# A change to a kernel

A Trainium2 kernel in raw Bass. Each change is traced through the code before it is run; then its result is given, and at the end why.

## The inputs

From the reference program:

~~~python
kernel_name = 'mk_adaln_ffn_d4_seqx_r8_ae2f1e'
~~~

The reference program's inputs, by name, type and shape:

~~~text
x: float32 [128, 32, 512]
cond_128: float32 [128, 128]
fside_S_0: float32 [32]
L0_cond_W0: float32 [128, 128]
L0_cond_b0: float32 [128]
L0_cond_W1: float32 [128, 128]
L0_cond_b1: float32 [128]
L0_cond_W2: float32 [128, 8]
L0_cond_b2: float32 [8]
L0_cond_weight: float32 [8, 32, 32, 1]
L0_cond_bias_k: float32 [8, 32]
L0_ffn_W_base: float32 [512, 512]
L0_ffn_b_base: float32 [512]
L0_ffn_W_gate: float32 [8, 512]
L0_ffn_A: float32 [8, 16, 512]
L0_ffn_B: float32 [8, 512, 16]
L1_cond_weight: float32 [32, 8, 9]
L1_cond_c_weight: float32 [32, 128]
L1_ffn_W_base: float32 [512, 512]
L1_ffn_b_base: float32 [512]
L1_ffn_W_router: float32 [8, 512]
L1_ffn_A_stack: float32 [8, 16, 512]
L1_ffn_B_stack: float32 [8, 512, 16]
L2_cond_W0: float32 [128, 128]
L2_cond_b0: float32 [128]
L2_cond_W1: float32 [128, 128]
L2_cond_b1: float32 [128]
L2_cond_W2: float32 [128, 8]
L2_cond_b2: float32 [8]
L2_cond_weight: float32 [8, 32, 32, 1]
L2_cond_bias_k: float32 [8, 32]
L2_ffn_rmsnorm_weight: float32 [512]
L2_ffn_Wg: float32 [1376, 512]
L2_ffn_Wu: float32 [1376, 512]
L2_ffn_Wd: float32 [512, 1376]
L3_cond_W0: float32 [128, 128]
L3_cond_b0: float32 [128]
L3_cond_W1: float32 [128, 128]
L3_cond_b1: float32 [128]
L3_cond_W2: float32 [128, 8]
L3_cond_b2: float32 [8]
L3_cond_weight: float32 [8, 32, 32, 1]
L3_cond_bias_k: float32 [8, 32]
L3_ffn_base_W: float32 [512, 512]
L3_ffn_base_b: float32 [512]
L3_ffn_router_W: float32 [15, 512]
L3_ffn_router_b: float32 [15]
L3_ffn_A: float32 [8, 16, 512]
L3_ffn_B: float32 [8, 512, 16]
L3_ffn_expert_map: int32 [15]
~~~

## The kernel

This version passes the check below. Parts that the changes do not touch are left out, as marked.

~~~python
import concourse.bass as bass
from concourse import mybir
from contextlib import ExitStack
P = 128
SAMPLES, CH, H = 128, 32, 512
ROWS = SAMPLES * CH
TILES = ROWS // P
SPT = P // CH
KH = H // P
EXPERTS, RANK = 8, 16
ER = EXPERTS * RANK
ROUTED = 15
INNER = 1376
ICH = 344
NCH = INNER // ICH
IK = (INNER + P - 1) // P
ILAST = INNER - (IK - 1) * P
PH = 4
NJ = H // PH
TAPS = 9
MAGIC = 12582912.0
QMAX = 127.0
NLOG = {0: EXPERTS, 1: EXPERTS, 3: ROUTED}
PADLOG = {0: 8, 1: 8, 3: 16}
NW = {l: H + ER + PADLOG[l] for l in (0, 1, 3)}
SCALING = {0: 1.0, 1: 2.0, 3: 2.0}
MLPS = (0, 2, 3)
MLPW = 2 * P + EXPERTS + 2
# ... lines 29 to 35 stand in the diff
        self.base, self.off, self.par, self.known = base, off, off % 2, known or {}
        self.at = base + off if isinstance(base, int) else self.value(1, 0)
    def value(self, mult, add):
        key = (mult, mult * self.off + add)
        if key in self.known:
            return self.known[key]
        return self.base * mult + key[1]
# ... lines 43 to 46 left out
def after(eng, sem, tile, per=1, step=None):
# ... lines 48 to 57 left out
    for sem, tile in uses:
# ... lines 59 to 62 left out
def build(nc, d):
    fp32, bf16, fp32r = mybir.dt.float32, mybir.dt.bfloat16, mybir.dt.float32r
    i32, u32 = mybir.dt.int32, mybir.dt.uint32
    ALU, ACT, AX = mybir.AluOpType, mybir.ActivationFunctionType, mybir.AxisListType
    ctx = ExitStack()
    with ctx:
        def sb(name, shape, dt=fp32):
            return ctx.enter_context(nc.sbuf_tensor(name, shape, dt))
        def sem(name):
            return ctx.enter_context(nc.semaphore(name))
        agg_dram = {l: nc.dram_tensor(f"agg{l}", (TILES, P, CH), fp32, kind="Internal").ap() for l in MLPS}
# ... lines 74 to 80 left out
        wgu = sb("wgu", [P, KH, 2 * INNER], bf16)
        wd = sb("wd", [P, IK, H], bf16)
        wgu_s = sb("wgu_s", [P, 2 * INNER])
        wd_s = sb("wd_s", [P, H])
        bias = {l: sb(f"bias{l}", [P, H]) for l in (0, 1, 3)}
# ... lines 86 to 88 left out
        ident = sb("ident", [P, P])
# ... lines 90 to 92 left out
        map_i, map_f = sb("map_i", [P, ROUTED], i32), sb("map_f", [P, ROUTED])
        member = sb("member", [P, EXPERTS, ROUTED])
        neg_half = sb("neg_half", [P, 1])
        x0, x1, x2 = ([sb(f"x{n}_{b}", [P, H]) for b in range(2)] for n in range(3))
# ... lines 97 to 111 left out
        cw = sb("cw", [P, H])
        q_t = sb("q_t", [P, KH, P], bf16)
        q2_t = sb("q2_t", [P, IK, P], bf16)
# ... lines 115 to 125 left out
        picked = sb("picked", [P, EXPERTS, ROUTED])
# ... lines 127 to 131 left out
        s1 = [sb(f"s1_{b}", [P, 1]) for b in range(2)]
        s2 = [sb(f"s2_{b}", [P, 1]) for b in range(2)]
        bias_col = {l: [sb(f"bias_col{l}_{b}", [P, 1]) for b in range(2)] for l in MLPS}
# ... lines 135 to 146 stand in the diff
        def part(width, parts=P):
            taken[0] += width
            return early[0:parts, taken[0] - width:taken[0]]
        mlp = part(3 * MLPW).rearrange("p (m n) -> p m n", m=3)
        cond_t, ctx_w, ctx_b = part(P), part(P), sb("ctx_b", [P, 1])
        mix = [part(H, EXPERTS) for _ in range(6)]
        att_t = part(3 * P, EXPERTS).rearrange("p (m n) -> p m n", m=3)
        bias_rows = part(3 * P, TILES).rearrange("p (m n) -> p m n", m=3)
        assert taken[0] <= KH * INNER
        mixb = sb("mixb", [8, 3, CH])
        b2row = sb("b2row", [P, 3, EXPERTS])
        h1, h2 = x0[1][:, 0:3 * P], xt[:, :, :, :].rearrange("p a b c -> p (a b c)")[:, 0:3 * P]
# ... lines 159 to 166 stand in the diff
        hb = bank["HB"]
# ... lines 168 to 175 stand in the diff
        in_x0 = [sem(f"in_x0_{b}") for b in range(2)]
        in_aw = {l: [sem(f"in_aw{l}_{b}") for b in range(2)] for l in MLPS}
# ... lines 178 to 188 stand in the diff
        col_ok = {l: sem(f"col_ok{l}") for l in MLPS}
        c_hi_ok, c_lo_ok, hl_mm, y_done, rt, exp_ok, hw_ok, hwt_mm, hwt_hi_ok, hwt_lo_ok, y_mm, xb_ok, x_ok = (
            {l: sem(f"{n}{l}") for l in (0, 1, 3)} for n in (
                "c_hi", "c_lo", "hl_mm", "y_done", "rt", "exp_ok", "hw_ok", "hwt_mm", "hwt_hi", "hwt_lo", "y_mm",
                "xb_ok", "x_ok"))
        t1_mm, xt_ok, t1b_mm, xp_hi_ok, xp_lo_ok, cv_mm, cz_ok, t1c_mm = (
            sem(n) for n in ("t1_mm", "xt_ok", "t1b_mm", "xp_hi", "xp_lo", "cv_mm", "cz_ok", "t1c_mm"))
        cw_ok, sq_ok, st, rms_ok, tq_mm, qt_ok = (sem(n) for n in ("cw_ok", "sq_ok", "st", "rms_ok", "tq_mm", "qt_ok"))
        am_done, rq = (sem(n) for n in ("am_done", "rq"))
        g_mm, u_mm, g_ok, silu_ok, u_ok, h_ok, am_ok = (
            sem(n) for n in ("g_mm", "u_mm", "g_ok", "silu", "u_ok", "h_ok", "am_ok"))
        st2, r2_ok, tq2_mm, q2t_ok, dn_mm, x3s_ok, x3_ok = (
            sem(n) for n in ("st2", "r2_ok", "tq2_mm", "q2t_ok", "dn_mm", "x3s_ok", "x3_ok"))
        pieces = []
        for l in (0, 1, 3):
            if l == 1:
                pieces.append((d["conv_w"].rearrange("p a n -> p (a n)"),
                               conv_hi[:, :, :].rearrange("p a n -> p (a n)"),
                               conv_lo[:, :, :].rearrange("p a n -> p (a n)"), 3 * P))
            for k in range(KH):
# ... lines 209 to 251 stand in the diff
            sp.dma_start(mlp[:, :, :], d["mlp"]).then_inc(in_mlp, 16)
            sp.dma_start(cond_t[:, :], d["cond_t"]).then_inc(in_cond, 16)
            sp.dma_start(b2row[:, :, :].rearrange("p a b -> p (a b)"),
                         d["b2"].broadcast_to((P, 3 * EXPERTS))).then_inc(in_mlp, 16)
            for n in range(6):
                sp.dma_start(mix[n], d["mix"][:, n // 2, (n % 2) * H:(n % 2 + 1) * H]).then_inc(in_mix, 16)
            sp.dma_start(mixb[:, :, :], d["mix"][:, :, AGG:AGG + CH]).then_inc(in_mix, 16)
            sp.dma_start(ctx_w, d["ctx_w"]).then_inc(in_ctx, 16)
# ... lines 260 to 290 stand in the diff
            def load_next(t):
                if t.live() and not (isinstance(t.at, int) and t.at == 0):
                    after(sp, x_ok[0], t.back(2))
                    sp.dma_start(x0[t.par][:, :], at(d["x"], t, P)).then_inc(in_x0[t.par], 16)
# ... lines 295 to 297 left out
            def store(t):
                if not t.live():
                    return
                after(sp, x_ok[3], t)
                sp.dma_start(at(d["out"], t, P), x3[t.par]).then_inc(out_stored[t.par], 16)
            def step(base, off, known=None):
# ... lines 304 to 341 stand in the diff
                known = {(1, c): sp.snap(i + c) for c in range(-5, 3)}
                known |= {(P, c * P): sp.snap(i * P + c * P) for c in (-4, -3, 1, 2)}
                step(i, 0, known)
# ... lines 345 to 347 left out
            for b in range(2):
                sp.wait_ge(out_stored[b], 16 * (TILES // 2))
        @block.gpsimd
        def _(pool):
            g = nc.gpsimd
            g.memset(ident[:, :], 0.0).then_inc(pool_const, 1)
# ... lines 354 to 411 left out
            def step(base, off):
# ... lines 413 to 415 left out
                add_bias(0, i, x0[i.par][:, :], (hi_ok[0], lo_ok[0]))
# ... lines 417 to 423 left out
                if t3.live():
                    after(pool, x3s_ok, t3)
                    g.tensor_tensor(x3[t3.par], x3[t3.par], x2[t3.par][:, :], ALU.add).then_inc(x3_ok, 1)
                    after(pool, x3_ok, t3)
                    low(3, t3, x3[t3.par], (xs_hi[3][:, :], hi_ok[3]), (xs_lo[3][:, :], lo_ok[3]))
                kernels(2, t2.back(-1))
                x0_low(i.back(-1))
# ... lines 431 to 450 stand in the diff
                step(i, 0)
                step(i, 1)
            for i in range(LAST_LOOP, STEPS):
                step(i - i % 2, i % 2)
        @block.scalar
        def _(act):
# ... lines 457 to 464 stand in the diff
                s.activation(h1[:, m * P:(m + 1) * P], bank["X1"][:, m * P:(m + 1) * P], ACT.Gelu,
                             bias=mlp[:, m, MLPW - 2:MLPW - 1]).then_inc(net_act, 1)
            act.wait_ge(net_mm, 6)
            for m in range(3):
                s.activation(h2[:, m * P:(m + 1) * P], bank["X2"][:, m * P:(m + 1) * P], ACT.Gelu,
                             bias=mlp[:, m, MLPW - 1:MLPW]).then_inc(net_act, 1)
            act.wait_ge(att_dve, 5)
            for m in range(3):
                s.activation(atte[:, m, :], attx[:, m, :], ACT.Exp, accum_out=atts[:, m:m + 1]).then_inc(net_act, 1)
            for n in range(2):
# ... lines 475 to 483 stand in the diff
            for n in range(2, piece_end[0]):
                split_hi(n)
            def x0_high(t):
                if not t.live():
                    return
                landed(act, in_x0, t)
                after(act, cond_mm[0], t.back(1))
                s.activation(xs_hi[0][:, :], x0[t.par][:, :], ACT.Copy).then_inc(hi_ok[0], 1)
            def cond_out(l, t):
# ... lines 493 to 496 left out
                s.activation(c_full[l], bank["X2" if l == 0 else "X3"][:, :], ACT.Identity,
                             bias=bias_col[l][t.par][:, :]).then_inc(cf_ok[l], 1)
# ... lines 499 to 530 left out
            def step(base, off):
# ... lines 532 to 547 left out
                def product_out(k):
                    after(act, tq2_mm, t3, 3, k + 1)
                    after(act, dn_mm, t3.back(1))
                    src = bank["GUG"[k]]
# ... lines 552 to 563 left out
                if t3.live():
                    product_out(2)
                    s.activation(q2_t[0:ILAST, IK - 1, :], bank["G"][0:ILAST, 2 * P:3 * P], ACT.Identity,
                                 bias=-MAGIC).then_inc(q2t_ok, 1)
# ... lines 568 to 573 left out
                if t2.live():
                    after(act, cw_ok, t2)
                    after(act, u_mm, t2.back(1), NCH)
                    s.activation(q_t[:, :, :].rearrange("p a b -> p (a b)"), bank["X1"][:, :], ACT.Square,
                                 bias=bias_col[2][t2.par][:, :], accum_out=ss[:, :]).then_inc(sq_ok, 1)
                x0_high(i.back(-1))
                exps(3, t4)
                if t3.live():
                    after(act, x3_ok, t3)
                    after(act, cond_mm[3], t3.back(1))
                    s.activation(xs_hi[3][:, :], x3[t3.par], ACT.Copy).then_inc(hi_ok[3], 1)
                if t2.live():
                    after(act, tq_mm, t2)
                    after(act, u_mm, t2.back(1), NCH)
                    s.activation(q_t[:, :, :].rearrange("p a b -> p (a b)"), bank["X1"][:, :], ACT.Identity,
                                 bias=-MAGIC).then_inc(qt_ok, 1)
                silu(0, t2)
                hwt_high(3, t4)
                if t1.live():
                    after(act, t1c_mm, t1)
                    after_last(act, (y_done[0], i), (y_done[1], t1.back(1)))
                    s.activation(c_hi[1][:, :, :].rearrange("p r (s c) -> p s r c", s=SPT),
                                 bank["X1"][:, :].rearrange("p (s r c) -> p s r c", s=SPT, r=PH),
                                 ACT.Copy).then_inc(c_hi_ok[1], 1)
                silu(1, t2)
# ... lines 599 to 647 stand in the diff
                step(i, 0)
                step(i, 1)
            for i in range(LAST_LOOP, STEPS):
                step(i - i % 2, i % 2)
        @block.vector
        def _(dve):
            v = nc.vector
# ... lines 655 to 662 stand in the diff
            dve.wait_ge(iota_ok, 2)
            v.tensor_copy(iota[:, :], iota_i[:, :]).then_inc(member_ok, 1)
            dve.wait_ge(in_map, 16)
            v.tensor_copy(map_f[:, :], map_i[:, :]).then_inc(member_ok, 1)
            dve.wait_ge(member_ok, 2)
            v.tensor_tensor(member[:, :, :], map_f[:, None, :].broadcast_to((P, EXPERTS, ROUTED)),
                            iota[:, :, None].broadcast_to((P, EXPERTS, ROUTED)), ALU.is_equal).then_inc(member_ok, 1)
            dve.wait_ge(in_mlp, 32)
            dve.wait_ge(net_mm, 9)
            lgs = bank["X3"][:, 0:3 * EXPERTS].rearrange("p (m e) -> p m e", m=3)
            v.tensor_tensor(att[:, :, :], lgs, b2row[:, :, :], ALU.add).then_inc(att_dve, 1)
            dve.wait_ge(att_dve, 1)
            v.tensor_reduce(attm[:, :], att[:, :, :], axis=AX.X, op=ALU.max).then_inc(att_dve, 1)
            dve.wait_ge(att_dve, 2)
            for m in range(3):
                v.tensor_scalar(attx[:, m, :], att[:, m, :], attm[:, m:m + 1], None,
                                ALU.subtract).then_inc(att_dve, 1)
            dve.wait_ge(net_act, 9)
            v.reciprocal(attr[:, :], atts[:, :]).then_inc(att_dve, 1)
            dve.wait_ge(att_dve, 6)
            for m in range(3):
                v.tensor_scalar(att[:, m, :], atte[:, m, :], attr[:, m:m + 1], None, ALU.mult).then_inc(att_dve, 1)
            dve.wait_ge(net_mm, 12)
            v.tensor_copy(att_t[:, :, :].rearrange("p m n -> p (m n)"), hb[0:8, 0:3 * P]).then_inc(att_dve, 1)
            for n in range(2):
# ... lines 688 to 698 stand in the diff
            v.tensor_copy(cond_bias[:, :, :].rearrange("p m t -> p (m t)"),
                          bank["X3"][:, P:P + 3 * TILES]).then_inc(c2_ok, 1)
            def bias_column(l, t):
# ... lines 702 to 704 left out
                v.tensor_copy(bias_col[l][t.par][:, :],
                              cond_bias[:, MLPS.index(l), bass.ds(t.at, 1)]).then_inc(col_ok[l], 1)
            def c_low(l, t):
# ... lines 708 to 710 left out
                v.tensor_tensor(c_lo[l][:, :, :].rearrange("p a b -> p (a b)"), bank["X2" if l == 0 else "X3"][:, :],
# ... lines 712 to 798 left out
                v.tensor_tensor(gu[:, c % 2, 0, :], bank["G"][:, 0:ICH], wgu_s[:, c * ICH:(c + 1) * ICH],
                                ALU.mult).then_inc(g_ok, 1)
                after(dve, u_mm, t, NCH, c + 1)
                v.tensor_tensor(gu[:, c % 2, 1, :], bank["U"][:, 0:ICH],
                                wgu_s[:, INNER + c * ICH:INNER + (c + 1) * ICH], ALU.mult).then_inc(u_ok, 1)
# ... lines 804 to 809 left out
            def step(base, off):
# ... lines 811 to 837 left out
                if t2.live():
# ... lines 839 to 841 left out
                    v.scalar_tensor_tensor(cw[:, :], bank["X1"][:, :], bias_col[2][t2.par][:, :], rmsw[:, :],
                                           ALU.add, ALU.mult).then_inc(cw_ok, 1)
                    after(dve, cw_ok, t2)
                    v.tensor_reduce(am[:, :], cw[:, :], axis=AX.X, op=ALU.max,
                                    apply_absolute_value=True).then_inc(am_done, 1)
# ... lines 847 to 851 left out
                    v.tensor_tensor(xp_lo[:, :, 1:1 + NJ], bank["X2"][:, :].rearrange("p (s j) -> p s j", s=SPT),
                                    xp_hi[:, :, 1:1 + NJ].bitcast(fp32), ALU.subtract).then_inc(xp_lo_ok, 1)
# ... lines 854 to 869 left out
                    v.scalar_tensor_tensor(x3[t3.par], bank["X3"][:, :], s2[t3.par][:, :], wd_s[:, :], ALU.mult,
                                           ALU.mult).then_inc(x3s_ok, 1)
# ... lines 872 to 884 left out
                if t1.live():
                    after(dve, c_hi_ok[1], t1)
                    v.tensor_tensor(c_lo[1][:, :, :].rearrange("p r (s c) -> p s r c", s=SPT),
                                    bank["X1"][:, :].rearrange("p (s r c) -> p s r c", s=SPT, r=PH),
                                    c_hi[1][:, :, :].rearrange("p r (s c) -> p s r c", s=SPT).bitcast(fp32),
                                    ALU.subtract).then_inc(c_lo_ok[1], 1)
# ... lines 891 to 894 left out
                largest(1, t2)
                gate_up(2, t2)
# ... lines 897 to 947 stand in the diff
            with dve.Fori(FIRST_LOOP, LAST_LOOP, 2) as i:
                step(i, 0)
# ... lines 950 to 953 left out
        def _(pe):
            mm = nc.tensor.matmul
            tr = nc.tensor.transpose
            pe.wait_ge(in_mlp, 32)
            pe.wait_ge(in_cond, 16)
            for m in range(3):
                mm(bank["X1"][:, m * P:(m + 1) * P], mlp[:, m, 0:P], cond_t[:, :], start=True,
                   stop=True).then_inc(net_mm, 1)
            pe.wait_ge(in_ctx, 32)
            mm(bank["YA"][:, 0:P], ctx_w, cond_t[:, :], start=True, stop=True).then_inc(ctx_mm, 1)
            for m in range(3):
                pe.wait_ge(net_act, m + 1)
                mm(bank["X2"][:, m * P:(m + 1) * P], mlp[:, m, P:2 * P], h1[:, m * P:(m + 1) * P], start=True,
                   stop=True).then_inc(net_mm, 1)
            for m in range(3):
                pe.wait_ge(net_act, m + 4)
                mm(bank["X3"][:, m * EXPERTS:(m + 1) * EXPERTS], h2[:, m * P:(m + 1) * P],
                   mlp[:, m, 2 * P:2 * P + EXPERTS], start=True, stop=True).then_inc(net_mm, 1)
            pe.wait_ge(ident_ok, 1)
            for m in range(3):
                pe.wait_ge(att_dve, 7 + m)
                tr(bank["HB"][0:8, m * P:(m + 1) * P], att[:, m, :], ident[:, :]).then_inc(net_mm, 1)
# ... lines 976 to 985 stand in the diff
            for m in range(3):
                last = tr(bank["X3"][:, P + m * TILES:P + (m + 1) * TILES], bias_rows[:, m, :],
                          ident[0:TILES, 0:TILES])
            last.then_inc(c2_mm, 1)
            pe.wait_ge(c2_ok, 1)
            def split_done(n):
                pe.wait_ge(w_hi_ok, n)
                pe.wait_ge(w_lo_ok, n)
# ... lines 994 to 1001 left out
            def turn_cond(l, t, b):
# ... lines 1003 to 1005 left out
                for k in range(KH):
                    last = tr(bank[b][:, k * P:(k + 1) * P], c_full[l][:, k * P:(k + 1) * P], ident[:, :])
                last.then_inc(ct_mm[l], 1)
            def hidden_logits(l, t, free):
# ... lines 1010 to 1014 left out
                for k in range(KH):
                    last = mm3(hb[:, 0:NW[l] - H], c_hi[l][:, k, :], c_lo[l][:, k, :], w_hi[l][:, k, H:],
                               w_lo[l][:, k, H:], k == 0, k == KH - 1)
                last.then_inc(hl_mm[l], 1)
            def base(l, t, free, ks=range(KH)):
# ... lines 1020 to 1023 left out
                for k in ks:
                    last = mm3(ybank[l][:, :], c_hi[l][:, k, :], c_lo[l][:, k, :], w_hi[l][:, k, 0:H],
# ... lines 1026 to 1040 left out
            def turn_product(t, k):
# ... lines 1042 to 1044 left out
                dst = bank["GUG"[k]]
                if k == 2:
                    after(pe, q2t_ok, t, 4, 1)
                for c in range(4 * k, min(4 * k + 4, IK)):
                    w = P if c < IK - 1 else ILAST
                    last = tr(dst[0:w, (c % 4) * P:(c % 4 + 1) * P], hh[:, c * P:c * P + w], ident[:, :])
# ... lines 1051 to 1065 left out
            def step(base_, off):
# ... lines 1067 to 1079 left out
                if t1.live():
                    after(pe, x_ok[0], t1)
                    after_last(pe, (c_lo_ok[0], i), (cz_ok, t2))
                    rows = x1[t1.par][:, :].rearrange("p (j q) -> p q j", q=PH)
                    for q in range(PH):
                        last = tr(bank["X2"][:, q * P:(q + 1) * P], rows[:, q, :], ident[:, :])
# ... lines 1086 to 1088 left out
                if t1.live():
                    after(pe, xt_ok, t1)
                    for s in range(SPT):
                        last = tr(bank["X2"][:, s * NJ:(s + 1) * NJ],
# ... lines 1093 to 1096 left out
                if t3.live():
                    after(pe, q2t_ok, t3, 4)
                    after_last(pe, (c_lo_ok[3], t4), (x3s_ok, t3.back(1)))
                    for c in range(IK):
                        w = P if c < IK - 1 else ILAST
                        last = mm(bank["X3"][:, :], q2_t[0:w, c, :], wd[0:w, c, :], start=(c == 0),
# ... lines 1103 to 1106 left out
                if t1.live():
# ... lines 1108 to 1110 left out
                    for n in range(3):
                        last = mm3(out, conv_hi[:, n, :], conv_lo[:, n, :], xp_hi[:, :, n:n + NJ],
                                   xp_lo[:, :, n:n + NJ], n == 0, n == 2)
                    last.then_inc(cv_mm, 1)
                if t2.live():
                    after(pe, rq, t2)
                    for k in range(KH):
                        last = tr(bank["X1"][:, k * P:(k + 1) * P], cw[:, k * P:(k + 1) * P], ident[:, :])
                    last.then_inc(tq_mm, 1)
# ... lines 1120 to 1122 left out
                if t1.live():
                    after(pe, cz_ok, t1)
                    after_last(pe, (qt_ok, t2), (c_lo_ok[1], t2))
                    for s in range(SPT):
                        last = tr(bank["X1"][:, s * P:(s + 1) * P], cz[:, s * NJ:(s + 1) * NJ], ident[:, :])
                    last.then_inc(t1c_mm, 1)
                base(3, t4, [], rear)
                gate_up(1, t2)
                lora(3, t4)
                hidden_logits(1, t1, [(hwt_lo_ok[3], t4), (hwt_lo_ok[0], i), (hwt_lo_ok[1], t2)])
# ... lines 1133 to 1160 stand in the diff
            for i in range(4, FIRST_LOOP):
                step(i - i % 2, i % 2)
            with pe.Fori(FIRST_LOOP, LAST_LOOP, 2) as i:
# ... lines 1164 to 1167 left out
def kernel(**inputs):
# ... lines 1169 to 1194 left out
    mix = np.stack([np.concatenate([a[f"L{l}_cond_weight"][..., 0].transpose(0, 2, 1).reshape(EXPERTS, AGG),
# ... lines 1196 to 1230 left out
~~~

## The check

Each version is built for the chip and then run in the instruction-level simulator with its race detector on. The run must end, and the outputs must be finite and agree with the reference within bounds. A version can fail by a data race, a semaphore race, a deadlock, NaN or inf, wrong values, a read of memory that it has not written, or a refusal by the build. The simulator fills memory that was never written with NaN and refuses most reads of bytes that still belong to an earlier tile.

## Change 1, to the kernel above

~~~diff
--- before.py
+++ after.py
@@ -29,7 +29,11 @@
 AGG = CH * CH
 FIRST_LOOP, LAST_LOOP = 6, 30
 STEPS = TILES + 4
-GUK = 22
+GUK = (2 * INNER + P - 1) // P
+GU_LAST = 2 * INNER - (GUK - 1) * P
+UNITS = GUK + KH
+QSLOTS = 5
+WSLOTS = 3
 RT, RT3 = 10, 11
 class Tile:
     def __init__(self, base, off, known=None):
@@ -135,12 +139,22 @@
         s1q = [sb(f"s1q_{b}", [P, 1]) for b in range(2)]
         am4, am2, s2r, s2inv = sb("am4", [P, NCH]), sb("am2", [P, 1]), sb("s2r", [P, 1]), sb("s2inv", [P, 1])
         gu = sb("gu", [P, 2, 2, ICH])
-        wslot = [gu[:, b].rearrange("p a n -> p (a n)") for b in range(2)]
+        gu_flat = gu[:, :, :, :].rearrange("p b a n -> p (b a n)")
+        wslot = [gu_flat[:, b * 2 * ICH:(b + 1) * 2 * ICH] for b in range(2)]
+        wslot = [gu_flat[:, b * 2 * ICH:(b + 1) * 2 * ICH] for b in range(2)]
+        wslot.append(q2_t[:, :, :].rearrange("p k n -> p (k n)").bitcast(fp32))
         late = sb("late", [P, INNER + 3 * H])
         hh = late[:, 0:INNER]
         x3 = [late[:, INNER + b * H:INNER + (b + 1) * H] for b in range(2)]
         c3_full = late[:, INNER + 2 * H:INNER + 3 * H]
-        qslot = [late[:, b * INNER:(b + 1) * INNER] for b in range(2)]
+        def unit_slot(u):
+            if u < GUK:
+                b = u % QSLOTS
+                return late[:, b * H:(b + 1) * H], b
+            b = QSLOTS - 2 if (u - GUK) % 2 == 0 else 0
+            return late[:, b * H:b * H + INNER], b
+        mixed = [[late[:, (2 * m + h) * H:(2 * m + h + 1) * H] for h in range(2)] for m in range(2)]
+        mixed.append([late[:, 4 * H:5 * H], x2[0][:, :]])
         c_full = {0: c0_full[:, :], 3: c3_full}
         early = wgu[:, :, :].rearrange("p k n -> p (k n)").bitcast(fp32)
         taken = [0]
@@ -159,8 +173,8 @@
         att, attx, atte = sb("att", [P, 3, EXPERTS]), sb("attx", [P, 3, EXPERTS]), sb("atte", [P, 3, EXPERTS])
         attm, atts, attr = sb("attm", [P, 3]), sb("atts", [P, 3]), sb("attr", [P, 3])
         aggb_sb = sb("aggb_sb", [P, 3, CH])
-        wam, winv = [sb(f"wam{b}", [P, 2]) for b in range(2)], [sb(f"winv{b}", [P, 2]) for b in range(2)]
-        wscale, wscale_t = sb("wscale", [P, GUK + KH]), cw[0:GUK + KH, 0:P]
+        wam, winv, wscale = (sb(n, [P, UNITS]) for n in ("wam", "winv", "wscale"))
+        wscale_t = cw[0:UNITS, 0:P]
         bank = {n: ctx.enter_context(nc.psum_tensor(n, [P, H], fp32))
                 for n in ("X1", "X2", "X3", "G", "U", "HB", "YA", "YB")}
         ybank = {0: bank["YA"], 1: bank["YB"], 3: bank["YA"]}
@@ -168,8 +182,8 @@
         HT = 256
         in_mlp, in_cond, in_ctx, in_mix, in_rows, in_map, in_c2 = (
             sem(n) for n in ("in_mlp", "in_cond", "in_ctx", "in_mix", "in_rows", "in_map", "in_c2"))
-        in_w = [sem(f"in_w{b}") for b in range(2)]
-        in_q = [sem(f"in_q{b}") for b in range(2)]
+        in_w = [sem(f"in_w{b}") for b in range(WSLOTS)]
+        in_q = [sem(f"in_q{b}") for b in range(QSLOTS)]
         in_scales = sem("in_scales")
         agg_out = [sem(f"agg_out{l}") for l in MLPS]
         scales_out, scales_mm, scales_ok = sem("scales_out"), sem("scales_mm"), sem("scales_ok")
@@ -178,11 +192,12 @@
         out_stored = [sem(f"out_stored{b}") for b in range(2)]
         pool_const, ident_ok, blocks_ok, iota_ok, member_ok, pads_ok = (
             sem(n) for n in ("pool_const", "ident_ok", "blocks_ok", "iota_ok", "member_ok", "pads_ok"))
-        net_mm, net_act, att_dve, mix_mm, mix_ev, ctx_mm, ctx_ok, c2_mm, c2_ok = (
-            sem(n) for n in ("net_mm", "net_act", "att_dve", "mix_mm", "mix_ev", "ctx_mm", "ctx_ok", "c2_mm", "c2_ok"))
+        net_mm, net_act, att_dve, mix_mm, ctx_mm, ctx_ok, c2_mm, c2_ok = (
+            sem(n) for n in ("net_mm", "net_act", "att_dve", "mix_mm", "ctx_mm", "ctx_ok", "c2_mm", "c2_ok"))
+        mix_ev = [sem(f"mix_ev{l}") for l in MLPS]
         w_hi_ok, w_lo_ok = sem("w_hi_ok"), sem("w_lo_ok")
-        q_am, q_s, q_max, q_scaled, q_clip, q_mm, q_ev = (
-            sem(n) for n in ("q_am", "q_s", "q_max", "q_scaled", "q_clip", "q_mm", "q_ev"))
+        q_am, q_s, q_max, q_mm, q_ev = (sem(n) for n in ("q_am", "q_s", "q_max", "q_mm", "q_ev"))
+        q_scaled = [sem(n) for n in ("q_scaled_act", "q_scaled_dve")]
         hi_ok, lo_ok, bd_full, bd_hi_ok, bd_lo_ok, cond_mm = (
             {l: sem(f"{n}{l}") for l in MLPS} for n in ("xs_hi", "xs_lo", "bd_full", "bd_hi", "bd_lo", "cond_mm"))
         cf_ok, ct_mm = ({l: sem(f"{n}{l}") for l in (0, 3)} for n in ("cf_ok", "ct_mm"))
@@ -209,43 +224,29 @@
                 pieces.append((d[f"w{l}"][:, k, :], w_hi[l][:, k, :], w_lo[l][:, k, :], NW[l]))
             pieces.append((d[f"b{l}"], b_hi[l][:, :], b_lo[l][:, :], H))
         piece_end = {0: 5, 1: 11, 3: 16}
-        quants = []
-        for j in range(11):
-            n = min(2, 22 - 2 * j)
-            quants.append(("gu", j, n))
-        for j in range(KH):
-            quants.append(("d", j, 1))
-        GU_LAST = 2 * INNER - 21 * P
-        def q_banks(item):
-            kind, j, n = quants[item]
-            out = []
-            if kind == "gu":
-                for a in range(n):
-                    c = 2 * j + a
-                    rows = P if c < 21 else GU_LAST
-                    out.append(([(rows, a * H + k * P, P) for k in range(KH)], ("gu", c, rows)))
-            else:
-                for g in range(3):
-                    ks = range(4 * g, min(4 * g + 4, IK))
-                    out.append(([(P, k * P, P if k < IK - 1 else ILAST) for k in ks], ("d", j, g)))
+        def unit_rows(u):
+            return GU_LAST if u == GUK - 1 else P
+        def unit_turns(u):
+            if u < GUK:
+                return [([(k * P, P) for k in range(KH)], wgu[:, :, u * P:u * P + unit_rows(u)])]
+            j, out = u - GUK, []
+            for g in range(0, IK, 4):
+                ks = range(g, min(g + 4, IK))
+                full = sum(k < IK - 1 for k in ks)
+                out.append(([(k * P, P if k < IK - 1 else ILAST) for k in ks],
+                            wd[:, g:g + full, j * P:(j + 1) * P]))
             return out
-        q_first = []
-        nb = 0
-        for it in range(len(quants)):
-            q_first.append(nb)
-            nb += len(q_banks(it))
-        q_total = nb
+        def unit_load(u):
+            return 16 * sum(unit_slot(v)[1] == unit_slot(u)[1] for v in range(u + 1))
+        turns_before = [0]
+        for u in range(UNITS):
+            turns_before.append(turns_before[-1] + len(unit_turns(u)))
+        QBANKS = ("G", "U", "X3")
+        MIXBANKS = (("G", "U"), ("X1", "X2"), ("YA", "X3"))
         def mm3(out, lh, ll, rh, rl, start, stop, **kw):
             nc.tensor.matmul(out, lh, rh, start=start, stop=False, **kw)
             nc.tensor.matmul(out, lh, rl, start=False, stop=False, **kw)
             return nc.tensor.matmul(out, ll, rh, start=False, stop=stop, **kw)
-        def clip_ranges(it):
-            kind, j, n = quants[it]
-            if kind == "d":
-                return [(P, 0, INNER)]
-            if 2 * j + n == 22:
-                return [(P, 0, H), (GU_LAST, H, 2 * H)]
-            return [(P, 0, n * H)]
         block = ctx.enter_context(nc.Block())
         @block.sync
         def _(sp):
@@ -260,31 +261,32 @@
             sp.dma_start(ctx_b[:, :], d["ctx_b"]).then_inc(in_ctx, 16)
             def piece(n):
                 src, _, _, w = pieces[n]
-                if n >= 2:
-                    sp.wait_ge(w_hi_ok, n - 1)
-                    sp.wait_ge(w_lo_ok, n - 1)
-                sp.dma_start(wslot[n % 2][:, 0:w], src).then_inc(in_w[n % 2], 16)
-            for n in range(2):
+                if n >= WSLOTS:
+                    sp.wait_ge(w_hi_ok, n - WSLOTS + 1)
+                    sp.wait_ge(w_lo_ok, n - WSLOTS + 1)
+                sp.dma_start(wslot[n % WSLOTS][:, 0:w], src).then_inc(in_w[n % WSLOTS], 16)
+            sp.dma_start(map_i[:, :], d["expert_map"].broadcast_to((P, ROUTED))).then_inc(in_map, 16)
+            for n in range(WSLOTS):
                 piece(n)
+            sp.dma_start(x0[0][:, :], d["x"][0:P]).then_inc(in_x0[0], 16)
             for r, (name, dst) in enumerate((("bias0", bias[0]), ("bias1", bias[1]), ("bias3", bias[3]),
                                              ("rmsw", rmsw))):
                 sp.dma_start(dst[:, :], d[name].broadcast_to((P, H))).then_inc(in_rows, 16)
             sp.dma_start(router_b[:, :], d["router_b"].broadcast_to((P, ROUTED))).then_inc(in_rows, 16)
-            sp.dma_start(map_i[:, :], d["expert_map"].broadcast_to((P, ROUTED))).then_inc(in_map, 16)
-            sp.dma_start(x0[0][:, :], d["x"][0:P]).then_inc(in_x0[0], 16)
             for m, l in enumerate(MLPS):
-                sp.wait_ge(mix_ev, 3 * m + 3)
-                sp.dma_start(agg_dram[l].rearrange("t (s i) o -> (t s) (i o)", s=SPT),
-                             qslot[m % 2][:, 0:AGG]).then_inc(agg_out[m], 16)
+                sp.wait_ge(mix_ev[m], 3)
+                for h in range(2):
+                    sp.dma_start(agg_dram[l].rearrange("t (s i) o -> (t s) (i o)", s=SPT)[:, h * H:(h + 1) * H],
+                                 mixed[m][h]).then_inc(agg_out[m], 16)
                 sp.dma_start(aggb_dram[l].rearrange("t (s o) -> (t s) o", s=SPT),
                              aggb_sb[:, m, :]).then_inc(agg_out[m], 16)
-            for n in range(2, piece_end[0]):
+            for n in range(WSLOTS, piece_end[0]):
                 piece(n)
             def params(l, t):
                 if not t.live():
                     return
                 k = MLPS.index(l)
-                sp.wait_ge(agg_out[k], 32)
+                sp.wait_ge(agg_out[k], 48)
                 after(sp, bd_full[l], t.back(2))
                 sp.dma_start(aw[l][t.par][:, :], at(agg_dram[l], t).rearrange("t p o -> (t p) o")).then_inc(
                     in_aw[l][t.par], 16)
@@ -304,38 +306,35 @@
                 i = Tile(base, off, known)
                 load_next(i.back(-1))
                 store(i.back(4))
-            def quant_loads():
-                for it, (kind, j, n) in enumerate(quants):
-                    if it < 2:
-                        for m in range(3):
-                            sp.wait_ge(agg_out[m], 32)
-                    else:
-                        sp.wait_ge(q_mm, q_first[it - 1])
-                    s = qslot[it % 2]
-                    if kind == "d":
-                        sp.dma_start(s[:, :], d["wd"][j * P:(j + 1) * P, :]).then_inc(in_q[it % 2], 16)
-                        continue
-                    for a in range(n):
-                        c = 2 * j + a
-                        rows = P if c < 21 else GU_LAST
-                        sp.dma_start(s[0:rows, a * H:(a + 1) * H],
-                                     d["wgu"][c * P:c * P + rows, :]).then_inc(in_q[it % 2], 16)
+            def unit(u):
+                dst, b = unit_slot(u)
+                if u < QSLOTS:
+                    for m in range(3):
+                        sp.wait_ge(agg_out[m], 48)
+                else:
+                    last = u - QSLOTS if u < GUK else u - 3 if u == GUK else u - 2
+                    sp.wait_ge(q_mm, turns_before[last + 1])
+                src = d["wgu"][u * P:u * P + unit_rows(u), :] if u < GUK else d["wd"][(u - GUK) * P:][0:P, :]
+                sp.dma_start(dst[0:unit_rows(u), :], src).then_inc(in_q[b], 16)
             for m, l in enumerate(MLPS):
-                sp.wait_ge(agg_out[m], 32)
+                sp.wait_ge(agg_out[m], 48)
                 sp.dma_start(bias_rows[:, m, :], aggb_dram[l]).then_inc(in_c2, 16)
             load_next(Tile(0, 0))
             step(0, 0)
             for n in range(piece_end[0], piece_end[1]):
                 piece(n)
+            for n in range(piece_end[1], piece_end[1] + WSLOTS):
+                piece(n)
             step(0, 1)
-            quant_loads()
+            for n in range(piece_end[1] + WSLOTS, piece_end[3]):
+                piece(n)
+            for u in range(UNITS):
+                unit(u)
             sp.wait_ge(scales_ok, 2)
             sp.dma_start(scales_dram.rearrange("a (c p) -> (a c) p", p=P), wscale_t).then_inc(scales_out, 16)
             sp.wait_ge(scales_out, 16)
             sp.dma_start(wgu_s[:, :], scales_dram[:, 0:2 * INNER].broadcast_to((P, 2 * INNER))).then_inc(in_scales, 16)
             sp.dma_start(wd_s[:, :], scales_dram[:, GUK * P:].broadcast_to((P, H))).then_inc(in_scales, 16)
-            for n in range(piece_end[1], piece_end[3]):
-                piece(n)
             for i in range(2, FIRST_LOOP):
                 step(i - i % 2, i % 2)
             with sp.Fori(FIRST_LOOP, LAST_LOOP, 2) as i:
@@ -431,20 +430,11 @@
                 gated(0, t2)
                 gated(1, t2)
                 gated(2, t2)
-            def quant_clip():
-                for it, (kind, j, n) in enumerate(quants):
-                    pool.wait_ge(q_scaled, 2 * (it + 1))
-                    rng = clip_ranges(it)
-                    for r, a, b in rng:
-                        v = qslot[it % 2][0:r, a:b]
-                        ins = g.tensor_scalar(v, v, MAGIC + QMAX, MAGIC - QMAX, ALU.min, ALU.max)
-                        ins.then_inc(q_clip, 2 // len(rng))
             pool.wait_ge(in_rows, 16 * 5)
             kernels(0, Tile(0, 0))
             x0_low(Tile(0, 0))
             step(0, 0)
             step(0, 1)
-            quant_clip()
             for i in range(2, FIRST_LOOP):
                 step(i - i % 2, i % 2)
             with pool.Fori(FIRST_LOOP, LAST_LOOP, 2) as i:
@@ -457,8 +447,8 @@
             s = nc.scalar
             def split_hi(n):
                 _, hi, _, w = pieces[n]
-                act.wait_ge(in_w[n % 2], 16 * (n // 2 + 1))
-                s.activation(hi, wslot[n % 2][:, 0:w], ACT.Copy).then_inc(w_hi_ok, 1)
+                act.wait_ge(in_w[n % WSLOTS], 16 * (n // WSLOTS + 1))
+                s.activation(hi, wslot[n % WSLOTS][:, 0:w], ACT.Copy).then_inc(w_hi_ok, 1)
             act.wait_ge(in_mlp, 32)
             act.wait_ge(net_mm, 3)
             for m in range(3):
@@ -475,9 +465,7 @@
                 split_hi(n)
             for m in range(3):
                 act.wait_ge(mix_mm, 3 * m + 1)
-                if m == 2:
-                    act.wait_ge(agg_out[0], 32)
-                s.activation(qslot[m % 2][:, 0:H], bank["G"][:, :], ACT.Copy).then_inc(mix_ev, 1)
+                s.activation(mixed[m][0], bank[MIXBANKS[m][0]][:, :], ACT.Copy).then_inc(mix_ev[m], 1)
             act.wait_ge(ctx_mm, 1)
             act.wait_ge(in_ctx, 32)
             s.activation(conv_bias[:, :], bank["YA"][:, 0:P], ACT.Identity, bias=ctx_b[:, :]).then_inc(ctx_ok, 1)
@@ -599,49 +587,36 @@
                 exps(1, t1)
                 silu(2, t2)
                 silu(3, t2)
-            def quant_act():
-                for it, (kind, j, n) in enumerate(quants):
-                    act.wait_ge(q_max, 2 * (it + 1))
-                    for a in range(2):
-                        if kind == "d":
-                            v = qslot[it % 2][:, a * (INNER // 2):(a + 1) * (INNER // 2)]
-                            sc = winv[it % 2][:, 0:1]
-                        else:
-                            rows = P if 2 * j + a < 21 else GU_LAST
-                            v = qslot[it % 2][0:rows, a * H:(a + 1) * H]
-                            sc = winv[it % 2][0:rows, a:a + 1]
-                        s.activation(v, v, ACT.Identity, scale=sc, bias=MAGIC).then_inc(q_scaled, 1)
-                    if it >= 1:
-                        quant_evac(it - 1)
-                quant_evac(len(quants) - 1)
-            def quant_evac(it):
-                for k, (_, target) in enumerate(q_banks(it)):
-                    n = q_first[it] + k
+            def unit_evac(u):
+                for k, (_, dst) in enumerate(unit_turns(u)):
+                    n = turns_before[u] + k
                     act.wait_ge(q_mm, n + 1)
-                    src = bank["GU"[n % 2]]
-                    if target[0] == "gu":
-                        _, c, rows = target
-                        s.activation(wgu[:, :, c * P:c * P + rows],
-                                     src[:, :].rearrange("p (k i) -> p k i", k=KH)[:, :, 0:rows], ACT.Identity,
-                                     bias=-MAGIC).then_inc(q_ev, 1)
-                    else:
-                        _, j, g3 = target
-                        w = 4 if g3 < 2 else 2
-                        ins = s.activation(wd[:, 4 * g3:4 * g3 + w, j * P:(j + 1) * P],
-                                           src[:, 0:w * P].rearrange("p (k i) -> p k i", k=w), ACT.Identity,
-                                           bias=-MAGIC)
-                        if g3 == 2:
-                            ins = s.activation(wd[0:ILAST, IK - 1, j * P:(j + 1) * P],
-                                               src[0:ILAST, 2 * P:3 * P], ACT.Identity, bias=-MAGIC)
-                        ins.then_inc(q_ev, 1)
+                    src = bank[QBANKS[n % 3]]
+                    full, rows = dst.shape[1], dst.shape[2]
+                    ins = s.activation(dst, src[:, 0:full * P].rearrange("p (k i) -> p k i", k=full)[:, :, 0:rows],
+                                       ACT.Identity, bias=-MAGIC)
+                    if u >= GUK and full < 3:
+                        ins = s.activation(wd[0:ILAST, IK - 1, (u - GUK) * P:(u - GUK + 1) * P],
+                                           src[0:ILAST, full * P:(full + 1) * P], ACT.Identity, bias=-MAGIC)
+                    ins.then_inc(q_ev, 1)
+            def quantise():
+                for u in range(0, UNITS, 2):
+                    act.wait_ge(q_max, u // 2 + 1)
+                    v = unit_slot(u)[0]
+                    s.activation(v, v, ACT.Identity, scale=winv[:, u:u + 1], bias=MAGIC).then_inc(q_scaled[0], 1)
+                    if u:
+                        unit_evac(u - 2)
+                        unit_evac(u - 1)
+                unit_evac(UNITS - 2)
+                unit_evac(UNITS - 1)
             x0_high(Tile(0, 0))
             step(0, 0)
             for n in range(piece_end[0], piece_end[1]):
                 split_hi(n)
             step(0, 1)
-            quant_act()
             for n in range(piece_end[1], piece_end[3]):
                 split_hi(n)
+            quantise()
             for i in range(2, FIRST_LOOP):
                 step(i - i % 2, i % 2)
             with act.Fori(FIRST_LOOP, LAST_LOOP, 2) as i:
@@ -655,8 +630,8 @@
             def split_lo(n):
                 _, hi, lo, w = pieces[n]
                 dve.wait_ge(w_hi_ok, n + 1)
-                v.tensor_tensor(lo, wslot[n % 2][:, 0:w], hi.bitcast(fp32), ALU.subtract).then_inc(w_lo_ok, 1)
-            v.memset(wscale[:, :], 1.0).then_inc(q_s, 1)
+                v.tensor_tensor(lo, wslot[n % WSLOTS][:, 0:w], hi.bitcast(fp32), ALU.subtract).then_inc(w_lo_ok, 1)
+            v.memset(wam[:, :], 1.0).then_inc(q_am, 1)
             for x in (xp_hi, xp_lo):
                 for j in (0, NJ + 1):
                     v.memset(x[:, :, j:j + 1].bitcast(fp32), 0.0).then_inc(pads_ok, 1)
@@ -688,11 +663,9 @@
                 split_lo(n)
             for m in range(3):
                 dve.wait_ge(mix_mm, 3 * m + 2)
-                if m == 2:
-                    dve.wait_ge(agg_out[0], 32)
-                v.tensor_copy(qslot[m % 2][:, H:2 * H], bank["U"][:, :]).then_inc(mix_ev, 1)
+                v.tensor_copy(mixed[m][1], bank[MIXBANKS[m][1]][:, :]).then_inc(mix_ev[m], 1)
                 dve.wait_ge(mix_mm, 3 * m + 3)
-                v.tensor_copy(aggb_sb[:, m, :], bank["YB"][:, m * P:m * P + CH]).then_inc(mix_ev, 1)
+                v.tensor_copy(aggb_sb[:, m, :], bank["YB"][:, m * P:m * P + CH]).then_inc(mix_ev[m], 1)
             for n in range(2, piece_end[0]):
                 split_lo(n)
             dve.wait_ge(c2_mm, 1)
@@ -897,51 +870,36 @@
                 router01_weigh(1, t1)
                 largest(2, t2)
                 gate_up(3, t2)
-            q_am_count, q_load_count, n_am, n_ld = [], [], 0, [0, 0]
-            for it, (kind, j, n) in enumerate(quants):
-                n_am += 2 if kind == "gu" and 2 * j + n == 22 else 1
-                n_ld[it % 2] += 16 * n
-                q_am_count.append(n_am)
-                q_load_count.append(n_ld[it % 2])
-            def quant_max():
-                for it, (kind, j, n) in enumerate(quants):
-                    b = it % 2
-                    dve.wait_ge(in_q[b], q_load_count[it])
-                    dve.wait_ge(q_scaled, max(2 * (it - 1), 0)) if it >= 2 else None
-                    if kind == "d":
-                        v.tensor_reduce(wam[b][:, 0:1], qslot[b][:, :], axis=AX.X, op=ALU.max,
+            def quantise():
+                def scaled(u):
+                    x = unit_slot(u)[0][0:unit_rows(u), :]
+                    v.tensor_scalar(x, x, winv[0:unit_rows(u), u:u + 1], MAGIC, ALU.mult,
+                                    ALU.add).then_inc(q_scaled[1], 1)
+                for u in range(0, UNITS, 2):
+                    for w in (u, u + 1):
+                        x, b = unit_slot(w)
+                        dve.wait_ge(in_q[b], unit_load(w))
+                        dve.wait_ge(q_am, 1)
+                        v.tensor_reduce(wam[0:unit_rows(w), w:w + 1], x[0:unit_rows(w), :], axis=AX.X, op=ALU.max,
                                         apply_absolute_value=True).then_inc(q_am, 1)
-                        dve.wait_ge(q_am, q_am_count[it])
-                        dst, rng = wscale[:, GUK + j:GUK + j + 1], [(P, 0, 1)]
-                    else:
-                        if 2 * j + n == 22:
-                            rng = [(P, 0, 1), (GU_LAST, 1, 2)]
-                        else:
-                            rng = [(P, 0, n)]
-                        for r, a0, a1 in rng:
-                            v.tensor_reduce(wam[b][0:r, a0:a1],
-                                            qslot[b][0:r, a0 * H:a1 * H].rearrange("p (a n) -> p a n", a=a1 - a0),
-                                            axis=AX.X, op=ALU.max, apply_absolute_value=True).then_inc(q_am, 1)
-                        dve.wait_ge(q_am, q_am_count[it])
-                        dst = wscale[:, 2 * j:2 * j + n]
-                    dve.wait_ge(q_s, 1)
-                    for k, (r, a0, a1) in enumerate(rng):
-                        v.tensor_scalar(dst[0:r, a0:a1], wam[b][0:r, a0:a1], 1.0 / QMAX, 1e-8, ALU.mult,
-                                        ALU.max).then_inc(q_s, 1)
-                    dve.wait_ge(q_s, 1 + q_am_count[it])
-                    for k, (r, a0, a1) in enumerate(rng):
-                        v.reciprocal(winv[b][0:r, a0:a1], dst[0:r, a0:a1]).then_inc(q_max, 2 // len(rng))
+                    dve.wait_ge(q_am, u + 3)
+                    v.tensor_scalar(wscale[:, u:u + 2], wam[:, u:u + 2], 1.0 / QMAX, 1e-8, ALU.mult,
+                                    ALU.max).then_inc(q_s, 1)
+                    dve.wait_ge(q_s, u // 2 + 1)
+                    v.reciprocal(winv[:, u:u + 2], wscale[:, u:u + 2]).then_inc(q_max, 1)
+                    dve.wait_ge(q_max, u // 2 + 1)
+                    scaled(u + 1)
             dve.wait_ge(c2_ok, 1)
             bias_column(0, Tile(0, 0))
             step(0, 0)
             for n in range(piece_end[0], piece_end[1]):
                 split_lo(n)
             step(0, 1)
-            quant_max()
-            dve.wait_ge(scales_mm, 1)
-            v.tensor_copy(wscale_t, bank["X3"][0:GUK + KH, 256:256 + P]).then_inc(scales_ok, 2)
             for n in range(piece_end[1], piece_end[3]):
                 split_lo(n)
+            quantise()
+            dve.wait_ge(scales_mm, 1)
+            v.tensor_copy(wscale_t, bank["YB"][0:UNITS, 256:256 + P]).then_inc(scales_ok, 2)
             dve.wait_ge(in_scales, 32)
             for i in range(2, FIRST_LOOP):
                 step(i - i % 2, i % 2)
@@ -976,10 +934,11 @@
             pe.wait_ge(in_mix, 16 * 7)
             for m in range(3):
                 pe.wait_ge(att_dve, 10)
+                for h in range(2):
+                    mm(bank[MIXBANKS[m][h]][:, :], att_t[:, m, :], mix[2 * m + h], start=True,
+                       stop=True).then_inc(mix_mm, 1)
                 if m:
-                    pe.wait_ge(mix_ev, 3 * m)
-                mm(bank["G"][:, :], att_t[:, m, :], mix[2 * m], start=True, stop=True).then_inc(mix_mm, 1)
-                mm(bank["U"][:, :], att_t[:, m, :], mix[2 * m + 1], start=True, stop=True).then_inc(mix_mm, 1)
+                    pe.wait_ge(mix_ev[m - 1], 3)
                 mm(bank["YB"][:, m * P:m * P + CH], att_t[:, m, :], mixb[:, m, :], start=True,
                    stop=True).then_inc(mix_mm, 1)
             pe.wait_ge(in_c2, 48)
@@ -1133,28 +1092,29 @@
                 gate_up(2, t2)
                 base(1, t1, [(x_ok[1], t2)], front)
                 gate_up(3, t2)
-            def quant_turn():
-                for it in range(len(quants)):
-                    pe.wait_ge(q_clip, 2 * (it + 1))
-                    for k, (parts, _) in enumerate(q_banks(it)):
-                        n = q_first[it] + k
-                        if n >= 2:
-                            pe.wait_ge(q_ev, n - 1)
-                        for a, (rows, col, w) in enumerate(parts):
-                            last = tr(bank["GU"[n % 2]][0:w, a * P:a * P + rows], qslot[it % 2][0:rows, col:col + w],
+            def quantise():
+                for u in range(UNITS):
+                    pe.wait_ge(q_scaled[u % 2], u // 2 + 1)
+                    rows, x = unit_rows(u), unit_slot(u)[0]
+                    for k, (parts, _) in enumerate(unit_turns(u)):
+                        n = turns_before[u] + k
+                        if n >= 3:
+                            pe.wait_ge(q_ev, n - 2)
+                        for a, (col, w) in enumerate(parts):
+                            last = tr(bank[QBANKS[n % 3]][0:w, a * P:a * P + rows], x[0:rows, col:col + w],
                                       ident[0:rows, 0:rows])
                         last.then_inc(q_mm, 1)
-                pe.wait_ge(q_max, 2 * len(quants))
-                tr(bank["X3"][0:GUK + KH, 256:256 + P], wscale[:, :], ident[:, :]).then_inc(scales_mm, 1)
+                pe.wait_ge(q_max, UNITS // 2)
+                tr(bank["YB"][0:UNITS, 256:256 + P], wscale[:, :], ident[:, :]).then_inc(scales_mm, 1)
                 pe.wait_ge(scales_ok, 2)
-                pe.wait_ge(q_ev, q_total)
+                pe.wait_ge(q_ev, turns_before[UNITS])
             split_done(piece_end[0])
             pe.wait_ge(ctx_ok, 1)
             step(0, 0)
             split_done(piece_end[1])
             pe.wait_ge(pads_ok, 4)
             step(0, 1)
-            quant_turn()
+            quantise()
             for i in range(2, 4):
                 step(0 + i - i % 2, i % 2)
             split_done(piece_end[3])
~~~

### Trace

1. The diff, in order.
 - Constants: `GUK` computed, `GU_LAST`, `UNITS`, `QSLOTS = 5`, `WSLOTS = 3`.
 - Buffers: third `wslot` over `q2_t`; `unit_slot` over `late`; `mixed` over `late` and `x2[0]`; `wam`, `winv`, `wscale` become [P, UNITS].
 - Semaphores: `in_w` x3, `in_q` x5, `mix_ev` per layer, `q_scaled` split in two, `q_clip` gone.
 - Helpers: `unit_rows`, `unit_turns`, `unit_load`, `turns_before`, `QBANKS` (G, U, X3), `MIXBANKS`.
 - SP: piece waits by `WSLOTS`, agg store in halves (count 48), `unit` loads, pieces before units.
 - Pool: clipping removed.
 - ACT: mix copies, `unit_evac`, `quantise` for even units.
 - DVE: mix copies, maxima in pairs, odd units scaled.
 - PE: mix matmuls on new banks, `quantise`, scales turned in YB.

2. Constants. `INNER` = 1376, so `GUK` = (2752+127)//128 = 22, `GU_LAST` = 2752-2688 = 64, `UNITS` = 26, `IK` = 11, `ILAST` = 96. 22 agrees with the old constant.

3. Slot extents. `late` has 1376+1536 = 2912 columns. Five slots of 512 end at 2560. A wd unit at b=3 covers 1536..2912, which fits exactly; at b=0 it covers 0..1376. `wslot[2]` is 11*128 bf16 = 704 fp32 against a largest piece of 512+128+16 = 656. In bounds. The duplicated `wslot` line only rebuilds the same list.

4. Piece ring. Piece n waits for both counts at n-2, meaning pieces 0..n-3 are split, and slot n%3 was last held by n-3. ACT waits `16 * (n // WSLOTS + 1)` on the slot's own semaphore. On SP, piece 13 before `step(0, 1)` needs count 11, reached by pieces 5..10, which ACT and DVE split before their `step(0, 1)`. Pieces 14 and 15 come after it on all queues. No cycle here.

5. Does `x2[0]`, holding mixed[2][1], get overwritten before its store has read it? SP issues `bias_rows` only after `agg_out[m]` reaches 48 for every m; PE waits `in_c2` 48 before the turns giving `c2_mm`; DVE waits `c2_ok` before `step(0, 0)`. Two half stores plus the bias store make 48, so the full count is awaited. Tile work on x2 lies behind it.

6. Mix banks. m=0 uses G and U; m=1 uses X1 and X2, whose last reads (h1, h2) precede `att_dve` 10; m=2 uses YA and X3. X3's logits were read by `att_dve` 1. What of YA? PE earlier ran `mm(bank["YA"][:, 0:P], ctx_w, cond_t...)`. Its only printed reader is ACT's `s.activation(conv_bias[:, :], bank["YA"][:, 0:P], ...)`, which stands after the whole loop of mix copies. The m=2 matmul writes `bank["YA"][:, :]` with start=True, without a wait on `ctx_ok`. ACT first passes `mix_mm` >= 7, issued on that very matmul, then copies YA, then reads YA[:, 0:P] for `conv_bias`. So the read is ordered after the overwrite and takes mix values. That is a certain wrong conv bias, finite, seen only when outputs are compared. The former banks for mixing were G and U, which kept YA intact.

7. Maxima counts. Memset gives `q_am` 1; after pair u there are 1+u+2 = u+3, matching `q_am, u + 3`. Unit 21 reduces 64 rows only, and the memset to 1.0 fills the other rows before `wscale[:, u:u + 2]` reads them. `q_s` and `q_max` reach u//2+1 per pair. The reciprocal is awaited before `scaled(u + 1)`.

8. Clipping removed: |x|/max * 127 stays at about 127 and the addition of MAGIC rounds to integers, so the clamp changes nothing material; the 1e-8 floor only shrinks values.

9. Loads, first trips. Units 0..4 wait on agg. Unit 5 waits `q_mm >= turns_before[1]` = 1, slot 0 free. Unit 12 waits for unit 7's turn, slot 2. Unit 22 (slot 3 wide) waits for unit 19: `q_mm` 20; it covers slots 3 and 4, held by 18 and 19. Unit 23 (slot 0 wide) waits last=21: `q_mm` 22. Unit 24 waits last=22: 25. Unit 25 waits last=23: `turns_before[24]` = 22+3+3 = 28. Memory reuse is safe; what of progress?

10. Middle trip, u=10. DVE needs loads 10 and 11, hence units 5 and 6 turned. Turn 6 needs `q_ev` 4; ACT, after its trip u=8, has evacuated units 0..7. Moves on. Trip u=22: load 23 needs turn 21, which needs `q_ev` 19; ACT trip 20 evacuated 18 and 19, giving 20. Moves on.

11. Last trip, u=24. ACT finished trip 22: it scaled unit 22, then `unit_evac(20)`, `unit_evac(21)`, so `q_ev` = 22. Its trip 24 starts with `act.wait_ge(q_max, u // 2 + 1)`, that is 13, before `unit_evac(u - 2)` for unit 22. DVE's 13th reciprocal follows the reductions of both units 24 and 25; the latter waits `in_q[0]`, hence unit 25's load. SP waits there for `q_mm` 28, every turn of unit 23.

12. PE: unit 22 has turns n=22, 23, 24, needing `q_ev` 20, 21, 22: all reached, `q_mm` = 25. Unit 23 has n=25, 26, 27; n=25 runs `pe.wait_ge(q_ev, n - 2)` = 23. `q_ev` stands at 22, and number 23 comes only from `unit_evac(22)`. The cycle: PE awaits `q_ev` 23, ACT awaits `q_max` 13, DVE awaits load 25, SP awaits `q_mm` 28, PE.

13. Can anything loosen it? One gate/up unit has one turn but a wd unit has three: `range(0, IK, 4)` gives 0, 4, 8. Each `unit_evac` turn increments `q_ev` once, so the evacuations ahead that suited single turns are absent. DVE has scaled unit 23 already, so no data wait helps. No order of completion changes these values.

14. Remaining places. G, U and X3 are first written in `quantise` after q_scaled, which follows DVE's and ACT's `step(0, 1)`. The scale turn in YB [26, 256:384] waits `q_max` 13 and is never reached. Operands of the new `tensor_scalar` are SBUF with a [P, 1] scalar, legal on VectorE.

15. Weighing: two certain faults. The YA overwrite would give wrong values at comparison, but the four-queue cycle at units 22..25 stops every schedule before any output is compared. The forecast is a deadlock.

Verdict before the run: it deadlocks (chance of passing: 2 in 100).

### Result

The version deadlocked.

~~~text
DeadlockException: Deadlock detected!
simulate(): machine quiescent with 39 timeline(s) still parked — deadlock:
  core 0 I-1169: parked on SemWait { wait: SyncWait { sync_type: semaphore, id: 153, ant_name: Some("q_max"), wait_mode: sem_ge_imm, wait_value: Some(13), wait_reg: None }, receive_overhead_ns: 8 }
  core 0 I-204: parked on SemWait { wait: SyncWait { sync_type: semaphore, id: 154, ant_name: Some("q_mm"), wait_mode: sem_ge_imm, wait_value: Some(28), wait_reg: None }, receive_overhead_ns: 0 }
  core 0 I-2259: parked on SemWait { wait: SyncWait { sync_type: semaphore, id: 110, ant_name: Some("in_q0"), wait_mode: sem_ge_imm, wait_value: Some(112), wait_reg: None }, receive_overhead_ns: 11 }
[cut]
~~~

## Trying a fix

Steps 11 and 12 found the deadlock: I-1169 is ACT awaiting `q_max` 13, I-204 SP awaiting `q_mm` 28, I-2259 DVE awaiting `in_q0` 112. The cut list hides PE. ACT must evacuate units 22 and 23 first. The patch also mends step 6's YA overwrite and the YB scale turn.

~~~diff
--- before.py
+++ after.py
@@ -243,5 +243,5 @@
             turns_before.append(turns_before[-1] + len(unit_turns(u)))
         QBANKS = ("G", "U", "X3")
-        MIXBANKS = (("G", "U"), ("X1", "X2"), ("YA", "X3"))
+        MIXBANKS = (("G", "U"), ("X1", "X2"), ("HB", "X3"))
         def mm3(out, lh, ll, rh, rl, start, stop, **kw):
             nc.tensor.matmul(out, lh, rh, start=start, stop=False, **kw)
@@ -602,8 +602,11 @@
             def quantise():
                 for u in range(0, UNITS, 2):
+                    if u > GUK:
+                        unit_evac(u - 2)
+                        unit_evac(u - 1)
                     act.wait_ge(q_max, u // 2 + 1)
                     v = unit_slot(u)[0]
                     s.activation(v, v, ACT.Identity, scale=winv[:, u:u + 1], bias=MAGIC).then_inc(q_scaled[0], 1)
-                    if u:
+                    if 0 < u <= GUK:
                         unit_evac(u - 2)
                         unit_evac(u - 1)
@@ -900,5 +903,5 @@
             quantise()
             dve.wait_ge(scales_mm, 1)
-            v.tensor_copy(wscale_t, bank["YB"][0:UNITS, 256:256 + P]).then_inc(scales_ok, 2)
+            v.tensor_copy(wscale_t, bank["G"][0:UNITS, 256:256 + P]).then_inc(scales_ok, 2)
             dve.wait_ge(in_scales, 32)
             for i in range(2, FIRST_LOOP):
@@ -1106,7 +1109,7 @@
                         last.then_inc(q_mm, 1)
                 pe.wait_ge(q_max, UNITS // 2)
-                tr(bank["YB"][0:UNITS, 256:256 + P], wscale[:, :], ident[:, :]).then_inc(scales_mm, 1)
+                pe.wait_ge(q_ev, turns_before[UNITS])
+                tr(bank["G"][0:UNITS, 256:256 + P], wscale[:, :], ident[:, :]).then_inc(scales_mm, 1)
                 pe.wait_ge(scales_ok, 2)
-                pe.wait_ge(q_ev, turns_before[UNITS])
             split_done(piece_end[0])
             pe.wait_ge(ctx_ok, 1)
~~~

Evacuating units 22 and 23 raises `q_ev` to 28, so PE reaches `q_mm` 28 and load 25 follows. HB is free after `att_dve` 10, and YA keeps the context product. YB likely holds layer 1's partial sum from `step(0, 1)`; G is free once `q_ev` reaches its total. The remaining risk is an unprinted use of a bank or of `x2[0]`, judged small. Chance of passing: 82 in 100.

The patched version passed the check.

The run confirms that the version completes and agrees with the reference; it was not run on a chip. The patch cures the cycle, but "ACT must evacuate units 22 and 23 first" is too strong: PE's turns 25 to 27 need `q_ev` 23 to 25, all from unit 22, and `q_ev` 28 comes after `q_mm` 28. The evacuation of unit 22 alone had to move before the wait for `q_max` 13; moving that of unit 23 adds an order that the cure does not need. The YB reason guessed at left-out lines; neither bank change was tested alone.

## Why change 1 failed

Waits that form a cycle cannot be met, whatever the timing; the rule comes from the code. The evacuations on which a load depends must stand before any wait on the same queue that needs that load.

The old kernel kept to this: ACT evacuated item it-2 before waiting for item it, and the load of item it needed only the turns up to item it-2 (`q_first[it - 1]`).

The same semaphore waits would hang a chip; not run.

The trace in hindsight. The forecast of a deadlock was right, and steps 11 and 12 decided it. The result settles step 13: nothing loosened the cycle. Step 6's second fault, the m=2 mix matmul overwriting YA before `conv_bias` reads it, stands before `quantise` on PE and ACT, so the failing run had already executed it; the deadlock came before any output was compared. The patched version does not have it, since `MIXBANKS` now uses HB there; the wrong values that step 6 foretells were not seen in any run. Steps 14 and 15 pass over a likely third fault: `ybank` gives layer 1 the bank YB, `base(1, t1, ...)` is issued in `step(0, 1)`, and the scale turn in `quantise` then writes YB before the next step. The patched version moves that turn to G, behind the wait for the full `q_ev`. The lines that finish the YB sum are not printed and no run isolated this, so it is inferred. Step 2's constants and step 9's load waits also hold on recount.

To carry over. A wait must not stand ahead of work on its own queue on which its count depends, directly or through other queues. When work is regrouped or its items take different numbers of turns, follow the counts by hand through each place where the pattern changes, here the last trips.
